# A change to a kernel

A Trainium2 kernel in raw Bass. Each change is traced through the code before it is run; then its result is given, and at the end why.

## The inputs

From the reference program:

~~~python
kernel_name = 'mk_vit_tower_postln_d1_tok_img768_r4_7d75a7'
~~~

The reference program's inputs, by name, type and shape:

~~~text
x: float32 [64, 3, 224, 224]
L0_tok_cls_token: float32 [1, 1, 192]
L0_tok_W: float32 [192, 6912]
L0_tok_b: float32 [192]
L0_attn_W_attn: float32 [192, 576]
L0_attn_b_attn: float32 [576]
L0_attn_W_proj: float32 [192, 192]
L0_attn_b_proj: float32 [192]
L0_ffn_ln1_g: float32 [192]
L0_ffn_ln1_b: float32 [192]
L0_ffn_qkv_w: float32 [576, 192]
L0_ffn_proj_w: float32 [192, 192]
L0_ffn_proj_b: float32 [192]
L0_ffn_ln2_g: float32 [192]
L0_ffn_ln2_b: float32 [192]
L0_ffn_gate_w: float32 [8, 192]
L0_ffn_gate_b: float32 [8]
L0_ffn_w1: float32 [8, 768, 192]
L0_ffn_b1: float32 [8, 768]
L0_ffn_w2: float32 [8, 192, 768]
L0_ffn_b2: float32 [8, 192]
~~~

## The kernel

This version passes the check below. Parts that the changes do not touch are left out, as marked.

~~~python
from contextlib import ExitStack
import numpy as np
import concourse.bass as bass
from concourse import mybir
F32 = mybir.dt.float32
I32 = mybir.dt.int32
ALU = mybir.AluOpType
ACT = mybir.ActivationFunctionType
AX_X = mybir.AxisListType.X
P = 128
BATCH, CHANNELS, SIDE = 64, 3, 224
IMGS = BATCH * CHANNELS
# ... lines 13 to 16 left out
BINS = 16
BIN = CROP * CROP // BINS
CHUNKS = BIN // 2 // P
DIM = 192
SEQ = BINS + 1
RECORDS = FREQ * FREQ
RECORD = CHANNELS * 2 * BATCH
HALF_BATCH = BATCH // 2
PARTS = 2 * CHANNELS
# ... lines 26 to 29 left out
TOKENS = BATCH * SEQ
HEADS, HEAD = 12, 16
KH = DIM // 2
HPH = HEADS // 2
UI = 8
UT = UI * SEQ
AUNITS = BATCH // UI
LANES = 4
LANE = P // LANES
HS = HPH * SEQ
SCALE = HEAD ** -0.5
EXPERTS, HIDDEN, TOPK = 8, 768, 2
HT = HIDDEN // P
REST = DIM - P
# ... lines 44 to 51 left out
def constants():
# ... lines 53 to 60 left out
    rec = (np.abs(kx) * FREQ + np.abs(ky)).reshape(BINS, BIN)
    sign = (ky * kx < 0).astype(np.int64).reshape(BINS, BIN)
    axis = ((ky == 0) | (kx == 0)).reshape(BINS, BIN)
    first = np.append(2 * np.arange(BIN // 2 - 1) + 1, 0)
# ... lines 65 to 67 left out
    first, second, fits = first[pairs], second[pairs], fits[:, pairs]
# ... lines 69 to 79 left out
    by_step = lambda a: a.reshape(BINS // 2, 2, CHUNKS, P).transpose(3, 0, 2, 1).reshape(P, 2 * BINS // 2 * CHUNKS)
# ... lines 81 to 87 left out
    swaps = np.stack([swap, 1 - swap], 1).astype(np.float32)
# ... lines 89 to 97 left out
    own_v = (np.arange(HS)[:, None] // SEQ == np.arange(DIM)[None, :] // HEAD % HPH).astype(np.float32)
    n = np.arange(P)
    e = np.arange(EXPERTS)
    return {"dft": dft, "rank_row": np.ascontiguousarray(rank_row), "swaps": swaps, "rank": rank, "causal": causal, "spread": spread, "own_v": own_v, "identity": np.eye(P, dtype=np.float32),
            "ring_pos": pe[1:].reshape(BINS // 2, 2, 1, DIM).repeat(BATCH, 2).transpose(1, 2, 0, 3).reshape(
                P, BINS // 2, DIM),
            "cls_pos": pe[None, 0],
            "own": (np.arange(KH)[:, None] // HEAD == np.arange(HPH)).astype(np.float32),
# ... lines 106 to 112 left out
def at_least(eng, sem, n):
    if not (isinstance(n, int) and n <= 0):
        eng.wait_ge(sem, n)
def pipeline(eng, step, first, loops, end):
    for t in range(first):
        step(t, t)
    for start, stop, unroll in loops:
        with eng.Fori(start // unroll, stop // unroll) as body:
            for j in range(unroll):
                step(body * unroll + j, start + j)
        first = stop
    for t in range(first, end):
        step(t, t)
# ... lines 126 to 128 left out
PASSES = 3
# ... lines 130 to 143 left out
def spectrum(nc, ctx, sem, xh, table, dft_in, power, w_tok, wt, wt_in, load_constants):
# ... lines 145 to 173 left out
    def last_channel(half, rows, cols):
        p, part = PASSES - 1, slice(half * 2 * HALF_BATCH, (half + 1) * 2 * HALF_BATCH)
        return (records[rows, cols, p, part],
                power[rows, p % R_BUFS].rearrange("p (k e) -> p k e", k=FREQ)[:, cols, part])
    def program_sync(sp):
        sp.sem_inc(root_room, R_GROUPS)
        def load(g, j):
            at_least(sp, fold_done, g - Y_RING + 1)
            at_least(sp, odd_fold, g - Y_RING + 1)
            sp.dma_start(img[:, j % Y_RING, :, :].rearrange("p h n -> p h n"),
                         xh[:, :, bass.ds(g * G_IMGS * SIDE, G_IMGS * SIDE)].rearrange("h p n -> p h n")
                         ).then_inc(img_in[j % Y_RING], 16)
        def part_of(p, lo, n, rows):
            sp.dma_start(records[rows, bass.ds(lo, n), p, :],
                         power[rows, p % R_BUFS].rearrange("p (k e) -> p k e", k=FREQ)[:, bass.ds(lo, n), :]
                         ).then_inc(stored[p], 16)
        def half_of(half):
            sp.dma_start(*last_channel(half, all_but_one, slice(0, FREQ))).then_inc(stored[PASSES - 1], 16)
            if half == 0:
                for cols in (slice(0, FREQ - 1), slice(FREQ - 1, FREQ)):
                    sp.dma_start(*last_channel(half, last_row, cols)).then_inc(stored[PASSES - 1], 16)
# ... lines 195 to 226 left out
    def program_pool(pool):
        def fold_group(g, j):
            pool.wait_ge(img_in[j % Y_RING], g // Y_RING * 16 + 16)
            at_least(pool, dft1_done, (g - FOLD_RING + 1) * UPG)
            pool.tensor_tensor(fold[:, j % FOLD_RING, 0], img[:, j % Y_RING, 0], img[:, j % Y_RING, 1], ALU.add
                               ).then_inc(fold_done, 1)
        def sum_group(g, j):
            pool.wait_ge(sq_done, UPG * (g + 1))
            at_least(pool, root_done, g - SS_RING + 1)
            for s in range(2):
                last = pool.tensor_tensor(ss[:, j % SS_RING, s], uv[:, j % UV_RING, s, :, 0:FREQ],
                                          uv[:, j % UV_RING, 1 - s, :, FREQ:PAIR], ALU.add)
            last.then_inc(ss_done, UPG)
        def step(t, j):
            if isinstance(t, int) and t == 0:
                pool.wait_ge(fold_done, 1)
            elif not isinstance(t, int) or t < GROUPS:
                fold_group(t, j)
            if not isinstance(t, int) or t >= SUM_LAG:
                sum_group(t - SUM_LAG, j - SUM_LAG)
        SUM_LAG = 3
        pipeline(pool, step, BODY_G, [(BODY_G, GROUPS, BODY_G)], GROUPS + SUM_LAG)
    def program_tensor(pe):
        pe.wait_ge(dft_in_s, 16)
        def first_dft(u, j):
# ... lines 252 to 255 left out
            for i in range(2):
                for chunk in range(2):
                    for part in range(2):
                        x0 = ((j % UPG) * 2 + i) * SIDE + chunk * HALF
                        col = chunk * PAIR + part * FREQ
                        last = pe.matmul(ps1[0:HALF, j % 2, i, col:col + FREQ],
                                         fold[:, j // UPG % FOLD_RING, part, x0:x0 + HALF],
                                         dft[:, part * FREQ:(part + 1) * FREQ], start=True, stop=True)
            last.then_inc(dft1_done, 1)
        def second_dft(u, j):
# ... lines 266 to 270 left out
            for part in range(2):
                last = pe.matmul(out[:, :, part * FREQ:(part + 1) * FREQ], dft[:, FREQ:PAIR],
                                 src[:, 1, :, (1 - part) * FREQ:(2 - part) * FREQ], start=True, stop=True)
            last.then_inc(dft2_done, 1)
        def step(t, j):
            if not isinstance(t, int) or t < UNITS:
                first_dft(t, j)
            if not isinstance(t, int) or t >= S2_LAG:
                second_dft(t - S2_LAG, j - S2_LAG)
        pipeline(pe, step, BODY_U, [(BODY_U, UNITS, BODY_U)], UNITS + S2_LAG)
    def program_scalar(act):
# ... lines 282 to 295 left out
        def root(g, j):
            act.wait_ge(ss_done, UPG * (g + 1))
            act.wait_ge(root_room, g + 1)
            out = R[:, bass.ds(g // PASS_GROUPS % R_BUFS, 1), bass.ds(g // HALF_GROUPS % 2, 1), :, :,
                    bass.ds(g % HALF_GROUPS * G_IMGS, G_IMGS)]
# ... lines 301 to 305 left out
        def step(t, j):
            dyn = not isinstance(t, int)
# ... lines 308 to 315 left out
        pipeline(act, step, BODY_U, [(BODY_U, UNITS, BODY_U)], UNITS + RT)
# ... lines 317 to 319 left out
    def program_vector(dve):
        def fold_columns(u, j):
# ... lines 322 to 324 left out
            for part, op in ((0, ALU.add), (1, ALU.subtract)):
                last = dve.tensor_tensor(folded[:, j % A_RING, part], near, far[:, j % 2], op)
# ... lines 327 to 332 left out
        def combine(u, j):
# ... lines 334 to 338 left out
            for part, op in ((0, ALU.subtract), (1, ALU.add)):
                last = dve.tensor_tensor(uv[:, j // UPG % UV_RING, part, i0:i0 + 2, :], even, odd[:, j % 2], op)
            last.then_inc(uv_done, 1)
        ODD = S2_LAG
        def step(t, j):
            if j % UPG == 0 and (not isinstance(t, int) or t + UPG < UNITS):
                fold_odd(t // UPG + 1, j // UPG + 1)
            if not isinstance(t, int) or t < UNITS:
                fold_columns(t, j)
            if not isinstance(t, int) or t >= ODD:
                combine(t - ODD, j - ODD)
        fold_odd(0, 0)
        dve.tensor_tensor(fold[:, 0, 0], img[:, 0, 0], img[:, 0, 1], ALU.add).then_inc(fold_done, 1)
        pipeline(dve, step, BODY_U, [(BODY_U, UNITS - BODY_U, BODY_U)], UNITS + ODD)
    return program_sync, program_pool, program_tensor, program_scalar, program_vector, stored, root_done
def tokens_of_rings(nc, ctx, sem, rank_row, swaps, index_in, a, table, raw, wt, wt_in, x_all, spare, W, xT, spectrum_done):
    ps = W["psum"]
    sb = lambda name, shape, dt=F32: ctx.enter_context(nc.sbuf_tensor(name, shape, dt))
    RING, SCALED, SWAPPED = 6, 3, 3
    rows = sb("rows", [P, RING, 2, RECORD])
    scaled = sb("scaled", [P, SCALED, 2, RECORD])
    points = W["tT_all"].rearrange("p a n -> p (a n)").rearrange("p (r c s h b) -> p r c s h b", r=SWAPPED, c=CHANNELS, s=2, h=2)
    in_normed = W["normed"].rearrange("p t e -> p (t e)")
    ends_scaled = in_normed[:, 0:2 * RECORD].rearrange("p (t e n) -> p t e n", t=2, e=2)
    patch = in_normed[:, 2 * RECORD:4 * RECORD].rearrange("p (t d s b) -> p t d s b", t=2, d=PARTS, s=2)
    tok = x_all[:, 0:BINS // 2, :]
    batchT = sb("batchT", [KH + 1, 2, 2, P])
    ends_of = [buf.rearrange("p (e n) -> p e n", e=2) for buf in (spare[:, 0:2 * RECORD], sb("ends", [P, 2 * RECORD])[:])]
    ends = lambda t: ends_of[t]
    q_all, k_own = W["q"], W["k_own"]
    ring_pos = W["z"].rearrange("p t e -> p (t e)")[:, 0:BINS // 2 * DIM].rearrange("p (q e) -> p q e", e=DIM)
    b_tok = sb("b_tok", [P, DIM])
    cls = sb("cls", [BATCH, DIM])
    cls_pos = sb("cls_pos", [BATCH, DIM])
    gathered = [sem(f"gathered{i}") for i in range(RING)]
    ends_in = [sem(f"ends_in{i}") for i in range(PATCHES)]
    patch_stored = [sem(f"patch_stored{i}") for i in range(2)]
    ends_scaled_done, patch_done = sem("ends_scaled_done"), sem("patch_done")
    scaled_done, points_done, points_used, tok_out = (
# ... lines 378 to 384 stand in the diff
    PATCH_AT = 1
    def by_pairs(eng, step):
# ... lines 387 to 393 stand in the diff
        for dst, src in ((ring_pos[:, :, :], a["ring_pos"]), (b_tok[:, :], a["b_tok"].to_broadcast([P, DIM])),
                         (cls[:, :], a["cls"].to_broadcast([BATCH, DIM])),
                         (cls_pos[:, :], a["cls_pos"].to_broadcast([BATCH, DIM]))):
            sp.dma_start(dst, src).then_inc(adds_in, 16)
        for t in range(PATCHES):
            sp.wait_ge(patch_done, 2 * (t + 1))
            sp.dma_start(table[RECORDS + t * P:RECORDS + (t + 1) * P, :],
                         patch[:, t % 2].rearrange("p d s b -> p (d s b)")).then_inc(patch_stored[t % 2], 16)
        ones = a["all_ones"].rearrange("(h p) n -> h (p n)", h=2)[:, 0:xT.shape[2]]
        sp.dma_start(xT[KH:KH + 1], ones[None, :, :]).then_inc(W["pads_set"], 16)
        sp.wait_ge(cls_set, 2)
        sp.dma_start(raw.rearrange("(b s) e -> b s e", s=SEQ)[:, 0, :], cls[:, :]).then_inc(cls_stored, 16)
    def store_tokens(sp):
        sp.wait_ge(tok_out, PAIRS)
        by_half = raw.rearrange("(b s) e -> b s e", s=SEQ)[:, 1:SEQ, :].rearrange("b (q h) e -> h b q e", h=2)
        for half in range(2):
            sp.dma_start(by_half[half], tok[half * BATCH:(half + 1) * BATCH, :, :]).then_inc(tok_stored, 16)
    def program_pool(pool):
        pool.wait_ge(index_in, 32)
        spectrum_done(pool)
        def patch_ends():
            for t in range(PATCHES):
                for e in range(2):
                    pool.indirect_dma_start(
                        out=ends(t)[:, e, :], out_offset=None, in_=table[0:RECORDS, :],
                        in_offset=bass.IndirectOffsetOnAxis(
                            ap=rank_row[:, 2 * STEPS + 2 * t + e, None], axis=0)).then_inc(ends_in[t], 16)
        def step(n, j):
            if j == PATCH_AT:
                patch_ends()
# ... lines 424 to 436 stand in the diff
        return buf[0:KH, :, 0:TOKENS].rearrange("p h (b s) -> p h s b", s=SEQ)[:, :, bass.ds(first, count), :]
    def lanes_at(first, count):
        return xT[0:KH].rearrange("p h (b s) -> p h s b", s=LANE)[:, :, bass.ds(first, count), :]
    def program_tensor(pe):
        pe.wait_ge(wt_in, 16 * CHANNELS)
        def turn(b, j):
            if isinstance(b, int) and b == 0:
                pe.wait_ge(W["in"], W["in_n"])
                pe.wait_ge(cls_set, 2)
                source, rows_of = cls, BATCH
            else:
                pe.wait_ge(tok_out, b)
                pe.wait_ge(batch_set, b)
                source, rows_of = tok[:, b - 1, :], P
            for h in range(2):
                last = pe.transpose(ps[0:KH, 2, h * P:h * P + rows_of], source[:, h * KH:(h + 1) * KH],
                                    W["identity"][0:rows_of, 0:rows_of])
            last.then_inc(turned, 1)
        def project(b, j):
            pe.wait_ge(batch_set, b + 1)
# ... lines 457 to 466 stand in the diff
            if q == 0 and chunk == CLS_TURN_AT:
                turn(0, 0)
            if q >= 1 and chunk == TURN_AT:
                turn(pair, q)
            if chunk == PROJECT_AT:
# ... lines 472 to 478 stand in the diff
                                     points[:, j % SWAPPED, c, s].rearrange("p h b -> p (h b)"), wt[:, c, s, chunk, :],
                                     start=(chunk == 0 and c == 0 and s == 0),
                                     stop=(chunk == CHUNKS - 1 and c == CHANNELS - 1 and s == 1))
            last.then_inc(points_used, 1)
        for n in range(STEPS):
            step(n, n, n // CHUNKS)
# ... lines 485 to 491 stand in the diff
                act.wait_ge(W["in"], W["in_n"])
            cls_batch = isinstance(b, int) and b == 0
            first, count = (0, 1) if cls_batch else (2 * b - 1, 2)
            n = count * BATCH
            act.wait_ge(turned, b + 1)
            part = ps[0:KH, 2, 0:2 * P].rearrange("p (h n) -> p h n", h=2)[:, :, 0:n]
            act.activation(lanes_at(first, count), part.rearrange("p h (s b) -> p h s b", b=BATCH), ACT.Copy)
            at_least(act, batch_mm, b)
            act.activation(batchT[0:KH, j % 2, :, 0:n], part, ACT.Copy).then_inc(batch_set, 1)
        def batch_q(b, j):
            cls_batch = isinstance(b, int) and b == 0
            first, count = (0, 1) if cls_batch else (2 * b - 1, 2)
            n = count * BATCH
            act.wait_ge(batch_mm, b + 1)
            part = ps[0:KH, 3, 0:2 * P].rearrange("p (h n) -> p h n", h=2)[:, :, 0:n]
            act.activation(by_position(q_all, first, count), part.rearrange("p h (s b) -> p h s b", b=BATCH), ACT.Copy
                           ).then_inc(q_out, 1)
        def scale_ends(t):
            act.wait_ge(ends_in[t], 32)
            at_least(act, patch_done, 2 * (t - 1))
            for e in range(2):
                act.activation(ends_scaled[:, t % 2, e, :].rearrange("p (d b) -> p d b", d=PARTS),
                               ends(t)[:, e, :].rearrange("p (d s b) -> p d s b", d=PARTS, s=2)[:, :, 1, :],
                               ACT.Identity, scale=swaps[:, 0, 2 * STEPS + 2 * t + e, None]).then_inc(ends_scaled_done, 1)
        def step(n, j, pair):
# ... lines 517 to 530 stand in the diff
            if chunk == Q_AT:
                batch_q(pair, q)
        act.wait_ge(index_in, 32)
        by_pairs(act, step)
        batch_copies(PAIRS, PAIRS)
        batch_q(PAIRS, PAIRS)
    def program_vector(dve):
        dve.memset(batchT[KH:KH + 1, :, 1, :], 1.0).then_inc(cls_set, 1)
        dve.wait_ge(index_in, 32)
# ... lines 540 to 547 stand in the diff
            dve.tensor_tensor(tok[:, bass.ds(q, 1), :], ps[:, j % 2, None, 0:DIM], ring_pos[:, bass.ds(q, 1), :], ALU.add
                              ).then_inc(tok_out, 1)
        def batch_k(b, h):
# ... lines 551 to 561 stand in the diff
                dve.wait_ge(ends_scaled_done, 2 * t + e + 1)
                dve.scalar_tensor_tensor(
                    out=patch[:, t % 2, :, e, :],
                    in0=ends(t)[:, e, :].rearrange("p (d s b) -> p d s b", d=PARTS, s=2)[:, :, 0, :],
                    scalar=swaps[:, 1, 2 * STEPS + 2 * t + e, None],
                    in1=ends_scaled[:, t % 2, e, :].rearrange("p (d b) -> p d b", d=PARTS),
                    op0=ALU.mult, op1=ALU.add).then_inc(patch_done, 1)
        def step(n, j, pair):
# ... lines 570 to 585 stand in the diff
            for h in range(2):
                if chunk == K_AT + h:
                    batch_k(pair, h)
        by_pairs(dve, step)
        finish(PAIRS - 1, PAIRS - 1)
        for h in range(2):
            batch_k(PAIRS, h)
    def done(eng):
        eng.wait_ge(cls_stored, 16)
        eng.wait_ge(tok_stored, 32)
        eng.wait_ge(turned, PAIRS + 1)
    return program_sync, program_pool, program_tensor, program_scalar, program_vector, done, store_tokens
def busy_work(pe, W, bank, count):
    wide = bank.rearrange("p (r n) -> p r n", n=P)
    for _ in range(count):
        pe.matmul(wide, W["identity"], W["all_ones"][:, None, :].to_broadcast([P, 4, P]), start=True, stop=True)
class Chain:
    def __init__(self, eng, sem, per):
        self.eng, self.sem, self.per = eng, sem, per
    def begin(self, item):
        self.base, self.n = item * self.per, 0
    def did(self, ins):
        self.n += 1
        return ins.then_inc(self.sem, 1)
    def wait(self):
        self.eng.wait_ge(self.sem, self.base + self.n)
    def end(self):
        assert self.n == self.per, self.n
def attention_buffers(sb, space):
    sizes = [AUNITS // 2 * UI * DIM, 2 * 2 * DIM, 4 * 2 * HEADS * SEQ, 2 * LANES * P, 2 * 2 * DIM]
    at = [sum(sizes[:n]) for n in range(6)]
# ... lines 617 to 629 left out
def inverse_root(pool, W, var, sem, done_before):
    pool.tensor_scalar(var, var, EPS, None, ALU.add).then_inc(sem, 1)
    pool.wait_ge(sem, done_before + 1)
    pool.tensor_tensor(var, var, W["minus_half"][:, :, None].to_broadcast([P, var.shape[1], 1]), ALU.pow
# ... lines 634 to 636 left out
        last = dve.bn_stats(st[:, t, :], x(t) if callable(x) else x[:, t, :])
# ... lines 638 to 640 left out
        last = dve.bn_aggr(mv[:, t, :], st[:, t, :])
    last.then_inc(sem, 1)
def normalise(dve, c, x, mv, out, powed, sem):
    dve.wait_ge(powed, 2 * (c + 1))
    for t in range(c * 3, c * 3 + 3):
        last = dve.tensor_scalar(out[:, t, :], x(t) if callable(x) else x[:, t, :], mv[:, t, 0:1], mv[:, t, 1:2], ALU.subtract, ALU.mult)
    last.then_inc(sem, 1)
def attention(sem, name, W, B, layer, raw, x_all, ready):
    S = lambda n: sem(f"{name}_{n}")
    psum = W["psum"]
    xT, q, k_own, v_own, v, s, mx, rs = W["xT"], W["q"], W["k_own"], B["v_own"], B["v"], B["s"], B["mx"], B["rs"]
# ... lines 652 to 656 left out
    SCORE_BANK, TURN_BANK, VALUE_BANK, V_BANK, BACK_BANK, OWN_BANK = 0, 1, 2, 3, 3, 4
# ... lines 658 to 671 left out
    def images_of(c):
        first, last = [min(BATCH, n * TC // SEQ) for n in (c, c + 1)]
        return first, BATCH if c == NC - 1 else last
    def spread_k(eng, c, h, source):
        first, last_img = images_of(c)
        n = (last_img - first) * SEQ
        return eng.tensor_tensor(k_own[:, h, :, first * SEQ:last_img * SEQ], source[:, None, :].to_broadcast([KH, HPH, n]),
                                 W["own"][:, :, None].to_broadcast([KH, HPH, n]), ALU.mult)
# ... lines 680 to 690 left out
    def qk_complete(eng):
        if L1:
            eng.wait_ge(q_act, NC * 2)
            eng.wait_ge(k_dve, NC * 2)
        else:
            eng.wait_ge(W["q_out"], BINS // 2 + 1)
            eng.wait_ge(W["k_out"], 2 * (BINS // 2 + 1))
# ... lines 698 to 726 left out
    def program_pool(pool):
# ... lines 728 to 735 left out
        for c in range(NC):
            pool.wait_ge(stat1, 2 * (c + 1))
            var = mv[:, c * 3:c * 3 + 3, 1:2]
            if not L1:
                root = both_roots[:, c * 3:c * 3 + 3, :]
                pool.tensor_scalar(root, var, 1.0 + EPS, EPS * EPS, ALU.mult, ALU.add).then_inc(pow0, 1)
                pool.wait_ge(pow0, 2 * c + 1)
                pool.tensor_tensor(root, root, W["minus_half"][:, :, None].to_broadcast([P, 3, 1]), ALU.pow).then_inc(pow0, 1)
            inverse_root(pool, W, var, pow1, 2 * c)
            if L1:
                pool.wait_ge(z_done, 3 * (c + 1))
                part = slice(c * 3, c * 3 + 3)
                pool.tensor_tensor(x_all[:, part, :], z[:, part, :], x_all[:, part, :], ALU.add).then_inc(twice, 1)
    def program_tensor(pe):
# ... lines 750 to 790 left out
        def scores(u):
            if u == 0:
                qk_complete(pe)
# ... lines 794 to 796 left out
            for g in range(2):
                for h in range(2):
                    for r in range(LANES):
                        first = image(u, g, r) * SEQ
                        last = pe.matmul(psum[r * LANE:(r + 1) * LANE, SCORE_BANK, (g * 2 + h) * HS:(g * 2 + h + 1) * HS],
                                         q[:, h, first:first + LANE], k_own[:, h, :, first:first + SEQ],
                                         start=True, stop=True)
            last.then_inc(sc_mm, 1)
        def p_transposes(u):
            pe.wait_ge(exped, u + 1)
            at_least(pe, pT_done, u)
            for n in range(LANES):
                last = pe.transpose(psum[0:HS, TURN_BANK, n * P:(n + 1) * P],
                                    s[:, u % 4, n * HPH:(n + 1) * HPH, :].rearrange("p h t -> p (h t)"), W["identity"])
# ... lines 811 to 826 left out
        def o_transposes(u):
# ... lines 828 to 830 left out
            for n in range(LANES):
                last = pe.transpose(psum[0:KH, BACK_BANK, n * P:(n + 1) * P],
                                    o[:, u % 2, n * HPH:(n + 1) * HPH, :].rearrange("p h d -> p (h d)"), W["identity"])
# ... lines 834 to 839 left out
            at_least(pe, z_done, t - 3)
            for h in range(2):
                last = pe.matmul(psum[:, OUT_BANK + t % 4, 0:DIM], xT[0:KH + h, h, t * P:(t + 1) * P],
                                 W["wp"][0:KH + h, h, :], start=(h == 0), stop=(h == 1))
            last.then_inc(proj, 1)
        def t_transposes(c):
            pe.wait_ge(normed, c + 1)
            at_least(pe, tT_done, 2 * c)
            for h in range(2):
                for i in range(3):
                    last = pe.transpose(psum[0:KH, h, i * P:(i + 1) * P],
                                        W["normed"][:, c * 3 + i, h * KH:(h + 1) * KH], W["identity"])
            last.then_inc(t_tr, 1)
        def router_logits(c):
            pe.wait_ge(tT_done, 2 * (c + 1))
            for t in range(c * 3, c * 3 + 3):
                for h in range(2):
                    last = pe.matmul(psum[:, 2, t * EXPERTS:(t + 1) * EXPERTS], W["tT"][:, h, t * P:(t + 1) * P],
                                     W["gate"][:, h, :], start=(h == 0), stop=(h == 1))
            last.then_inc(W["logits_mm"], 1)
        if L1:
            spare = psum[:, V_BANK, :]
            x_transposes(0)
            busy_work(pe, W, spare, 1)
            x_transposes(1)
            busy_work(pe, W, spare, 1)
            projections(0)
            x_transposes(2)
            busy_work(pe, W, spare, 1)
            projections(1)
# ... lines 870 to 876 stand in the diff
        out_projection(0)
        values(G - 1)
        o_transposes(G - 3)
        out_projection(1)
        out_projection(2)
        o_transposes(G - 2)
        out_projection(3)
        o_transposes(G - 1)
        for t in range(4, TT):
            out_projection(t)
        if not L1:
            busy_work(pe, W, psum[:, V_BANK, :], 1)
        else:
            pe.wait_ge(less, G)
            pe.wait_ge(o_done, G)
            pe.wait_ge(pT_done, G)
            for c in range(NC + 1):
                if c == 0:
                    busy_work(pe, W, psum[:, V_BANK, :], 1)
                if c < NC:
                    t_transposes(c)
                if c == 0:
                    busy_work(pe, W, psum[:, V_BANK, :], 2)
                if c >= 1:
                    router_logits(c - 1)
    def program_scalar(act):
        act.wait_ge(W["in"], W["in_n"])
        def copy_xT(c):
            for h in range(2):
                act.wait_ge(x_tr, 2 * c + h + 1)
                for at, img, count, pos, n in lane_parts(c):
                    last = act.activation(lanes[:, h, img:img + count, pos:pos + n],
                                          psum[0:KH, X_BANK + h, at:at + count * n].rearrange("p (b s) -> p b s", s=n),
                                          ACT.Identity, scale=W["g1"][:, h:h + 1], bias=W["b1"][:, h:h + 1])
# ... lines 911 to 921 left out
        def exponent(u):
            act.wait_ge(less, u + 1)
            act.activation(s[:, u % 4], s[:, u % 4], ACT.Exp, scale=SCALE).then_inc(exped, 1)
# ... lines 925 to 928 left out
        def copy_oT(u):
            act.wait_ge(o_tr, u + 1)
            turned = psum[0:KH, BACK_BANK, 0:LANES * P].rearrange("p (g h r t) -> p h g r t", g=2, h=2, r=LANES)
            for h in range(2):
                last = act.activation(
                    xT[0:KH, h, u * UT:(u + 1) * UT].rearrange("p (g r t) -> p g r t", g=2, r=LANES),
                    turned[:, h, :, :, 0:SEQ], ACT.Copy)
# ... lines 936 to 944 left out
        if L1:
            for c in range(NC):
                act.wait_ge(t_tr, c + 1)
                for h in range(2):
                    act.activation(W["tT"][:, h, c * TC:(c + 1) * TC], psum[0:KH, h, 0:TC], ACT.Identity,
                                   scale=W["g2"][:, h:h + 1], bias=W["b2"][:, h:h + 1]).then_inc(tT_done, 1)
    def program_vector(dve):
# ... lines 952 to 965 left out
        def mask_and_max(u):
# ... lines 967 to 969 left out
            if not L1:
                dve.tensor_tensor(s[:, u % 4], scores, W["causal"][:, None, :].to_broadcast([P, 2 * HEADS, SEQ]), ALU.add
# ... lines 972 to 976 left out
            dve.tensor_tensor(s[:, u % 4], scores, mx[:, u, :, None].to_broadcast([P, 2 * HEADS, SEQ]), ALU.subtract
                              ).then_inc(less, 1)
        def sums(u):
            dve.wait_ge(exped, u + 1)
            dve.tensor_reduce(rs[:, u, :], s[:, u % 4], AX_X, ALU.add).then_inc(summed, 1)
            dve.wait_ge(summed, 2 * u + 1)
            dve.reciprocal(rs[:, u, :], rs[:, u, :]).then_inc(summed, 1)
        def share_out(u):
# ... lines 985 to 987 left out
            dve.tensor_tensor(o[:, u % 2], psum[:, value_bank(u), 0:2 * DIM].rearrange("p (h d) -> p h d", d=HEAD),
                              rs[:, u, :, None].to_broadcast([P, 2 * HEADS, HEAD]), ALU.mult).then_inc(o_done, 1)
        def place_v(u):
            dve.wait_ge(own_mm, u + 1)
            for r in range(0, LANES, 2):
                last = dve.tensor_tensor(v_own[u // (G // 2)][:, u % (G // 2), r:r + 2],
                                         psum[0:HS, OWN_BANK + r:OWN_BANK + r + 2, 0:2 * DIM].rearrange(
                                             "p r (g e) -> p r g e", g=2),
                                         W["own_v"][:, None, None, :].to_broadcast([HS, 2, 2, DIM]), ALU.mult)
            last.then_inc(v_done, 1)
        by_units([(1, mask_and_max), (2, sums), (1, place_v), (3, share_out)])
        def twice_normalised(c):
            dve.wait_ge(pow0, 2 * (c + 1))
            for t in range(c * 3, c * 3 + 3):
                last = dve.tensor_scalar(W["normed"][:, t, :], z[:, t, :], mv[:, t, 0:1], both_roots[:, t, :], ALU.subtract, ALU.mult)
            last.then_inc(xin_done, 1)
        for c in range(NC + 1):
            if c < NC:
                if not L1:
                    dve.wait_ge(raw_in[c], 32 if c == NC - 1 else 16)
                for t in range(c * 3, c * 3 + 3):
                    dve.wait_ge(proj, t + 1)
                    dve.tensor_tensor(z[:, t, :], psum[:, OUT_BANK + t % 4, 0:DIM], x_all[:, t, :], ALU.add
# ... lines 1011 to 1022 left out
    def added(eng):
        eng.wait_ge(z_done, TT)
    def done(eng):
        eng.wait_ge(normed, NC)
        if L1:
            eng.wait_ge(tT_done, 2 * NC)
            eng.wait_ge(twice, NC)
    return program_sync, program_pool, program_tensor, program_scalar, program_vector, added, done
def experts(nc, ctx, sem, W, x_all, xs, results, out, attention_done):
# ... lines 1032 to 1052 left out
    count = sb("count", [P, EXPERTS])
# ... lines 1054 to 1095 left out
    def by_tiles(eng, parts):
        lags = max(lag for lag, _ in parts)
        def step(n, j):
            for lag, f in parts:
                if not isinstance(n, int) or lag <= n < MT + lag:
                    f(n - lag, (j - lag) % U)
        first = 2 * U
        pipeline(eng, step, first, [(first, MT, U)], MT + lags)
    def load_choice(eng, k):
        for j in range(4):
            eng.wait_ge(y_sent[j], 16 * (MT // 4))
        at = k * TPAD
        for c in range(NC):
            full = min((c + 1) * 3, SHARE_T)
            eng.dma_start(back[:, c * 3:full, k, :],
                          results[at + c * TC:at + full * P, :].rearrange("(t p) e -> p t e", p=P)).then_inc(back_in[c], 16)
        eng.dma_start(back[0:TAIL, SHARE_T, k, :], results[at + SHARE_T * P:at + TOKENS, :]).then_inc(back_in[NC - 1], 16)
# ... lines 1113 to 1115 left out
    def expert_of(i, engine):
        return nc.values_load(tile_expert[0:1, bass.ds(i, 1)], engines=[engine], min_val=0, max_val=EXPERTS - 1,
# ... lines 1118 to 1132 left out
    def program_pool(pool):
# ... lines 1134 to 1138 left out
        pool.tensor_tensor(numbered[:, :, :, :], numbered[:, :, :, :],
                           W["row_number"][:, :, :, None].to_broadcast([P, TOPK, TT, MT]), ALU.mult).then_inc(numbers_set, 1)
        def gather_rows(i):
            at_least(pool, x_tr, i - 3)
            pool.indirect_dma_start(out=rowin[:, i % 4, :], out_offset=None, in_=xs, in_offset=bass.IndirectOffsetOnAxis(
                ap=token_at[:, i, None], axis=0)).then_inc(row_in[i % 4], 16)
        def scatter_results(i):
            pool.wait_ge(y_done, i + 1)
            pool.indirect_dma_start(out=results, out_offset=bass.IndirectOffsetOnAxis(
# ... lines 1148 to 1158 left out
    def program_tensor(pe):
        attention_done(pe)
        pe.wait_ge(W["in"], W["in_n"])
        busy_work(pe, W, psum[:, 3, :], 3)
# ... lines 1163 to 1165 left out
        for ahead in range(TT):
            later = TT - ahead
            last = pe.matmul(psum[:, 1, (ahead + 1) * EXPERTS:(TT + 1) * EXPERTS].rearrange("p (t e) -> p t e", t=later),
                             W["all_ones"], both[:, ahead, None, :].to_broadcast([P, later, EXPERTS]),
# ... lines 1170 to 1175 left out
        busy_work(pe, W, psum[:, 6, :], 6)
# ... lines 1177 to 1186 left out
        busy_work(pe, W, psum[:, 6, :], 4)
# ... lines 1188 to 1193 left out
        def hidden(i, j):
# ... lines 1195 to 1201 left out
            for m in range(HT):
                part = slice(m % 2 * REST, (m % 2 + 1) * REST)
                last = pe.matmul(block_of(m), w1_now[part, j % 2, HIDDEN + m // 2 * P:HIDDEN + (m // 2 + 1) * P],
                                 rowT[part, j % 2, 1, :], start=False, stop=(m >= HT - 2))
                if m >= HT - 2:
                    last.then_inc(h_mm, 1)
        def results(i, j):
            e = expert_of(i, mybir.EngineType.PE)
            if isinstance(i, int) and i == 0:
# ... lines 1211 to 1213 left out
            for m in range(HT):
                last = pe.matmul(psum[:, 6 + j % 2, 0:DIM], hT[:, j % 2, m * P:(m + 1) * P],
                                 w2[:, bass.ds(e, 1), m, :].rearrange("p a n -> p (a n)"),
# ... lines 1217 to 1226 left out
        busy_work(pe, W, psum[:, 0, :], 2)
# ... lines 1228 to 1235 left out
    def program_scalar(act):
# ... lines 1237 to 1242 left out
        def copy_rowT(i, j):
            act.wait_ge(x_tr, i + 1)
            at_least(act, h_mm, 2 * (i - 1))
            for k in range(2):
                act.activation(rowT[:, j % 2, k, :], psum[:, 0, k * P:(k + 1) * P], ACT.Identity,
                               scale=W["g2_rows"][:, k:k + 1], bias=W["be2_rows"][:, k:k + 1]).then_inc(rowT_done, 1)
# ... lines 1249 to 1258 left out
        for k in range(TOPK):
            for t in range(TT):
                last = act.activation(diag[:, k, t, :], W["identity"], ACT.Copy, scale=share[:, t, k:k + 1])
# ... lines 1262 to 1269 left out
    def program_vector(dve):
# ... lines 1271 to 1276 left out
        c.did(dve.tensor_tensor(logits[:, :, :], psum[:, 2, 0:TT * EXPERTS].rearrange("p (t e) -> p t e", t=TT),
                                W["gate_b"][:, None, :].to_broadcast([P, TT, EXPERTS]), ALU.add))
# ... lines 1279 to 1290 left out
        for k in range(TOPK):
            last = dve.tensor_tensor(pick[:, k], W["iota"][:, None, 0:EXPERTS].to_broadcast([P, TT, EXPERTS]),
                                     topf[:, :, k, None].to_broadcast([P, TT, EXPERTS]), ALU.is_equal)
        c.did(last)
        c.wait()
        c.did(dve.tensor_tensor(both[:, 0:TT, :], pick[:, 0], pick[:, 1], ALU.add))
# ... lines 1297 to 1300 left out
        c.did(dve.tensor_scalar(den[:, :], e21[:, :], 1.0, None, ALU.add))
# ... lines 1302 to 1304 left out
        c.did(dve.tensor_tensor(share[:, :, 1], e21[:, :], share[:, :, 0], ALU.mult))
        c.wait()
        for k in range(TOPK):
            dve.tensor_tensor(weighted[:, k], pick[:, k], share[:, :, k, None].to_broadcast([P, TT, EXPERTS]),
                              ALU.mult).then_inc(sh, 1)
        dve.wait_ge(sh, TOPK)
        dve.tensor_tensor(cw[:, :, :], weighted[:, 0], weighted[:, 1], ALU.add).then_inc(cw_set, 1)
        dve.wait_ge(route_mm, 1)
        c.did(dve.tensor_copy(count[:, :], psum[:, 1, TT * EXPERTS:(TT + 1) * EXPERTS]))
        c.wait()
        c.did(dve.tensor_tensor(over[:, :, :], count[:, :, None].to_broadcast([P, EXPERTS, TT]),
                                W["multiples"][:, None, :].to_broadcast([P, EXPERTS, TT]), ALU.is_gt))
        c.wait()
        c.did(dve.tensor_reduce(tiles[:, :], over[:, :, :], AX_X, ALU.add))
        c.wait()
        c.did(dve.tensor_tensor(upto[:, :, :], tiles[:, None, :].to_broadcast([P, EXPERTS, EXPERTS]), W["not_past"],
                                ALU.mult))
        c.wait()
        c.did(dve.tensor_reduce(end[:, :], upto[:, :, :], AX_X, ALU.add))
        c.wait()
        dve.tensor_tensor(start[:, :], end[:, :], tiles[:, :], ALU.subtract).then_inc(sh, 1)
        dve.tensor_tensor(past[:, :, :], end[0:1, None, :].to_broadcast([1, MT, EXPERTS]),
                          W["iota"][0:1, 0:MT, None].to_broadcast([1, MT, EXPERTS]), ALU.is_le).then_inc(sh, 1)
        dve.wait_ge(sh, TOPK + 2)
        dve.tensor_reduce(tile_f[:, :], past[:, :, :], AX_X, ALU.add).then_inc(sh, 1)
        dve.scalar_tensor_tensor(out=place[:, :, :], in0=start[:, None, :].to_broadcast([P, TT, EXPERTS]),
                                 scalar=float(P), in1=psum[:, 1, 0:TT * EXPERTS].rearrange("p (t e) -> p t e", t=TT),
                                 op0=ALU.mult, op1=ALU.add).then_inc(sh, 1)
        dve.wait_ge(sh, TOPK + 4)
        dve.tensor_scalar(tile_f[:, :], tile_f[:, :], float(EXPERTS - 1), None, ALU.min).then_inc(sh, 1)
        for k in range(TOPK):
            dve.tensor_tensor(picked[:, k], pick[:, k], place[:, :, :], ALU.mult).then_inc(sh, 1)
        dve.wait_ge(sh, 5 + 2 * TOPK)
        dve.tensor_reduce(slot_f[:, :, :], picked[:, :, :, :], AX_X, ALU.add).then_inc(sh, 1)
        dve.tensor_copy(tile_expert[:, :], tile_f[:, :]).then_inc(slot_done, 1)
        dve.wait_ge(sh, 6 + 2 * TOPK)
        c.did(dve.tensor_scalar(in_tiles[:, :, :], slot_f[:, :, :], 1.0 / P, None, ALU.mult))
        c.wait()
        c.end()
        dve.tensor_tensor(reached[:, :, :, :], W["iota"][:, None, None, 0:MT + 1].to_broadcast([P, TOPK, TT, MT + 1]),
                          in_tiles[:, :, :, None].to_broadcast([P, TOPK, TT, MT + 1]), ALU.is_le).then_inc(reach_set, 1)
        dve.tensor_scalar(place_f[:, :, :], slot_f[:, :, :], float(P), None, ALU.add).then_inc(placed, 1)
        dve.wait_ge(reach_set, 1)
        dve.tensor_reduce(in_tiles[:, :, :], reached[:, :, :, :], AX_X, ALU.add).then_inc(placed, 1)
        dve.wait_ge(placed, 2)
        dve.scalar_tensor_tensor(out=place_f[:, :, :], in0=in_tiles[:, :, :], scalar=-float(P), in1=place_f[:, :, :],
                                 op0=ALU.mult, op1=ALU.add).then_inc(placed, 1)
# ... lines 1352 to 1354 left out
        for piece in range(HERE_PIECES):
            some = slice(piece * per, (piece + 1) * per)
            dve.tensor_tensor(here[:, :, some, :], W["iota"][:, None, None, :].to_broadcast([P, TOPK, per, P]),
                              place_f[:, :, some, None].to_broadcast([P, TOPK, per, P]), ALU.is_equal).then_inc(here_set, 1)
        dve.wait_ge(inverse_mm, 1)
        found = psum[:, INVERSE_BANK, 0:MT]
        dve.tensor_scalar(token_f[:, :], found, float(TPAD), -float(TPAD), ALU.is_gt, ALU.mult).then_inc(sh, 1)
        dve.scalar_tensor_tensor(out=row_f[:, :], in0=found, scalar=0.0, in1=W["spare_row"], op0=ALU.is_equal, op1=ALU.mult
                                 ).then_inc(sh, 1)
        dve.wait_ge(sh, 8 + 2 * TOPK)
        dve.scalar_tensor_tensor(out=token_f[:, :], in0=found, scalar=-1.0, in1=token_f[:, :], op0=ALU.add, op1=ALU.add
                                 ).then_inc(sh, 1)
        dve.scalar_tensor_tensor(out=row_f[:, :], in0=found, scalar=-1.0, in1=row_f[:, :], op0=ALU.add, op1=ALU.add
# ... lines 1368 to 1375 left out
        def place_w1(i, j):
            e = expert_of(i, mybir.EngineType.DVE)
            at_least(dve, g_done, 2 * (i - 1))
            dve.tensor_copy(w1_now[:, j % 2, None, :], w1[:, bass.ds(e, 1), :]).then_inc(w1_set, 1)
# ... lines 1380 to 1395 left out
INPUTS = ["dft", "rank_row", "swaps", "ring_pos", "cls_pos", "causal", "spread", "own_v", "identity", "own", "before", "all_ones", "iota", "row_number", "spare_row",
          "multiples", "not_past", "x", "cls", "w_tok", "b_tok",
          "wqk0", "wv0", "bqk0", "bv0", "wp0", "bp0", "wqk1", "wv1", "wp1", "bp1",
          "g1", "be1", "g2", "be2", "gate", "gate_b", "w1", "w2", "b2", "g2_rows", "be2_rows"]
def build(nc, a, out):
# ... lines 1401 to 1405 left out
    with ExitStack() as ctx:
        sem = lambda name: ctx.enter_context(nc.semaphore(name))
        rank_row = ctx.enter_context(nc.sbuf_tensor("rank_row", list(a["rank_row"].shape), I32))
        swaps = ctx.enter_context(nc.sbuf_tensor("swaps", list(a["swaps"].shape), F32))
        index_in, wt_in = sem("index_in"), sem("wt_in")
        power = ctx.enter_context(nc.sbuf_tensor("power", [P, R_BUFS, FREQ * 2 * BATCH], F32))
        again = power[:].rearrange("p u n -> p (u n)")
        K_SIZE = HEADS * TOKENS
        W1_SIZE, W2_SIZE = EXPERTS * W1_COLS, EXPERTS * HT * DIM
        WT_SIZE = CHANNELS * 2 * CHUNKS * DIM
        WT_AT = R_BUFS * FREQ * 2 * BATCH - WT_SIZE
        k_own = again[0:KH, 0:K_SIZE].rearrange("p (a h t) -> p a h t", a=2, t=TOKENS)
# ... lines 1418 to 1425 left out
        def constant(name, shape, *, source=None, broadcast=False):
            buf = sb(f"c_{name}", shape)
            src = a[source or name]
            loads.append((buf[:], src.to_broadcast(shape) if broadcast else src))
            return buf[:]
        shared = {}
        for name, shape in (("identity", [P, P]), ("own", [KH, HPH]), ("before", [P, P]), ("all_ones", [P, P]),
# ... lines 1433 to 1451 left out
        def load_constants(sp):
            sp.dma_start(rank_row[:, :], a["rank_row"]).then_inc(index_in, 16)
            sp.dma_start(swaps[:, :, :], a["swaps"]).then_inc(index_in, 16)
# ... lines 1455 to 1459 left out
        def spectrum_done(eng):
            eng.wait_ge(root_done, GROUPS)
            for s in stored[:-1]:
                eng.wait_ge(s, STORES)
            eng.wait_ge(stored[-1], 96)
        psum = ctx.enter_context(nc.psum_tensor("psum", [P, 8, 512], F32))
# ... lines 1466 to 1468 left out
        xT, q = sb("xT", [KH + 1, 2, BATCH * LANE]), sb("q", [KH, 2, TPAD])
        shared.update(psum=psum, minus_half=minus_half[:, :], fills_set=fills_set, pads_set=pads_set,
                      tT=tT_all[0:KH], tT_all=tT_all[:], normed=sb("normed", [P, TT, DIM]),
                      z=sb("z", [P, TT, DIM]), xT=xT, q=q, k_own=k_own, q_out=sem("q_out"), k_out=sem("k_out"), logits_mm=sem("logits_mm"),
# ... lines 1473 to 1477 left out
        with ExitStack() as second:
            rings = tokens_of_rings(nc, second, sem, rank_row, swaps, index_in, a, table, raw, wt, wt_in, x_all, again[:, K_SIZE:WT_AT], layers[0], xT,
# ... lines 1480 to 1533 left out
def kernel(**inputs):
# ... lines 1535 to 1537 left out
    x = np.roll(i["x"], (BATCH // 2, CHANNELS // 2), axis=(0, 1))
# ... lines 1539 to 1545 left out
    arrays = dict(
        const,
        x=np.stack([x[:HALF], x[:HALF - 1:-1]]).reshape(2, HALF, IMGS * SIDE),
        cls=i["L0_tok_cls_token"].reshape(1, DIM), w_tok=w_tok.transpose(3, 0, 1, 2, 4), b_tok=i["L0_tok_b"][None],
# ... lines 1550 to 1565 left out
    out = nc.dram_tensor("out_0", (BATCH, SEQ, DIM), F32, kind="ExternalOutput").ap()
    build(nc, aps, out)
    return _run(nc, [feed], core_ids=[0]).results[0]["out_0"]
~~~

## The check

Each version is built for the chip and then run in the instruction-level simulator with its race detector on. The run must end, and the outputs must be finite and agree with the reference within bounds. A version can fail by a data race, a semaphore race, a deadlock, NaN or inf, wrong values, a read of memory that it has not written, or a refusal by the build. The simulator fills memory that was never written with NaN and refuses most reads of bytes that still belong to an earlier tile. The race detector takes semaphore waits and drains, with what follows from them, as order. Queue order serves between TensorE's matmuls and transposes, except in the row-tile case below; on another engine it does not order a compute instruction's write after an earlier compute instruction's read, whatever the distance. It also counts as data races, when nothing orders them, two engines on one PSUM bank and 32-partition quadrant, reads included; two matmuls from different row tiles of one tiling mode into one bank and quadrant; and two Pool instructions in which different Q7 cores both read or both write the same 16 partitions, the cores being counted from each operand's start partition. A wait on an engine's compute instruction covers its earlier compute instructions. Most reads of SBUF or PSUM bytes last written under another tensor's name are refused, padding included.

## Change 1, to the kernel above

~~~diff
--- before.py
+++ after.py
@@ -378,7 +378,8 @@
         sem("scaled_done"), sem("points_done"), sem("points_used"), sem("tok_out"))
     tok_stored = sem("tok_stored")
     adds_in, adds_set, cls_set, cls_stored = sem("adds_in"), sem("adds_set"), sem("cls_set"), sem("cls_stored")
-    turned, batch_set, batch_mm = sem("turned"), sem("batch_set"), sem("batch_mm")
+    turned, batch_set, batch_mm, last_k, last_half = [
+        sem(n) for n in ("turned", "batch_set", "batch_mm", "last_k", "last_half")]
     q_out, k_out = W["q_out"], W["k_out"]
     PAIRS = BINS // 2
     STEPS = PAIRS * CHUNKS
@@ -387,7 +388,7 @@
         def pair(q, jq):
             for chunk in range(CHUNKS):
                 step(q * CHUNKS + chunk, jq * CHUNKS + chunk, q)
-        pipeline(eng, pair, 2, [(2, PAIRS, 2)], PAIRS)
+        pipeline(eng, pair, 2, [(2, PAIRS - 2, 2)], PAIRS)
     FINISH_AT, TURN_AT, COPY_AT, PROJECT_AT, K_AT, Q_AT, CLS_TURN_AT = 2, 3, 5, 6, 7, 8, 3
     def program_sync(sp):
         spectrum_done(sp)
@@ -424,13 +425,13 @@
             if j == PLAIN:
                 for s in patch_stored:
                     pool.wait_ge(s, 16 * PATCHES // 2)
-            at_least(pool, points_done, n - RING + 1)
+            at_least(pool, points_done, 2 * (n - RING + 1))
             for half in range(2):
                 pool.indirect_dma_start(
                     out=rows[:, j % RING, half, :], out_offset=None,
                     in_=table[0:RECORDS if j < PLAIN else ROWS, :],
                     in_offset=bass.IndirectOffsetOnAxis(ap=rank_row[:, 2 * j + half, None], axis=0)
-                ).then_inc(gathered[j % RING], 16)
+                ).then_inc(last_half if n == STEPS - 1 and half == 1 else gathered[j % RING], 16)
         for n in range(STEPS):
             step(n, n)
     def by_position(buf, first, count):
@@ -457,10 +458,13 @@
             at_least(pe, q_out, b)
             at_least(pe, k_out, 2 * b)
             n = BATCH if isinstance(b, int) and b == 0 else P
-            for t in range(4):
+            at_end = isinstance(b, int) and b == PAIRS
+            for t in ((2, 3, 0, 1) if at_end else range(4)):
                 for h in range(2):
                     last = pe.matmul(ps[0:KH, 3 + t // 2, t % 2 * P:t % 2 * P + n], W["wqk"][0:KH + h, h, t * KH:(t + 1) * KH],
                                      batchT[0:KH + h, j % 2, h, 0:n], start=(h == 0), stop=(h == 1))
+                if at_end and t == 3:
+                    last.then_inc(last_k, 1)
             last.then_inc(batch_mm, 1)
         def step(n, j, pair):
             q, chunk = j // CHUNKS, j % CHUNKS
@@ -472,7 +476,7 @@
                 project(pair, q)
             if chunk == 0:
                 at_least(pe, tok_out, pair - 1)
-            pe.wait_ge(points_done, n + 1)
+            pe.wait_ge(points_done, 2 * (n + 1))
             for c in range(CHANNELS):
                 for s in range(2):
                     last = pe.matmul(ps[:, q % 2, 0:DIM],
@@ -485,7 +489,7 @@
         turn(PAIRS, PAIRS)
         busy_work(pe, W, ps[:, 7, :], 1)
         project(PAIRS, PAIRS)
-        busy_work(pe, W, ps[:, 7, :], 3)
+        busy_work(pe, W, ps[:, 7, :], 1)
     def program_scalar(act):
         def batch_copies(b, j):
             if isinstance(b, int) and b == 0:
@@ -517,14 +521,16 @@
             if isinstance(n, int) and j == PATCH_AT:
                 for t in range(PATCHES):
                     scale_ends(t)
-            act.wait_ge(gathered[j % RING], n // RING * 32 + 32)
-            at_least(act, points_done, n - SCALED + 1)
+            at_end = isinstance(n, int) and n == STEPS - 1
+            act.wait_ge(gathered[j % RING], n // RING * 32 + (16 if at_end else 32))
+            at_least(act, points_done, 2 * (n - SCALED + 1))
             for half in range(2):
-                last = act.activation(scaled[:, j % SCALED, half, :].rearrange("p (d s b) -> p d s b", d=PARTS, s=2),
+                if at_end and half == 1:
+                    act.wait_ge(last_half, 16)
+                act.activation(scaled[:, j % SCALED, half, :].rearrange("p (d s b) -> p d s b", d=PARTS, s=2),
                                       rows[:, j % RING, half, :].rearrange("p (d s b) -> p d s b", d=PARTS, s=2
                                                                            )[:, :, ::-1, :], ACT.Identity,
-                                      scale=swaps[:, 0, bass.ds(2 * n + half, 1)])
-            last.then_inc(scaled_done, 1)
+                                      scale=swaps[:, 0, bass.ds(2 * n + half, 1)]).then_inc(scaled_done, 1)
             q, chunk = j // CHUNKS, j % CHUNKS
             if chunk == COPY_AT:
                 batch_copies(pair, q)
@@ -540,8 +546,9 @@
         dve.wait_ge(W["in"], W["in_n"])
         dve.wait_ge(adds_in, 64)
         dve.tensor_tensor(cls[:, :], cls[:, :], cls_pos[:, :], ALU.add).then_inc(cls_set, 1)
-        dve.tensor_tensor(ring_pos[:, :, :], ring_pos[:, :, :], b_tok[:, None, :].to_broadcast([P, BINS // 2, DIM]),
-                          ALU.add).then_inc(adds_set, 1)
+        dve.scalar_tensor_tensor(out=ring_pos[:, :, :], in0=ring_pos[:, :, :], scalar=1.0,
+                                 in1=b_tok[:, None, :].to_broadcast([P, BINS // 2, DIM]), op0=ALU.mult, op1=ALU.add
+                                 ).then_inc(adds_set, 1)
         dve.wait_ge(adds_set, 1)
         def finish(q, j):
             dve.wait_ge(points_used, (q + 1) * CHUNKS)
@@ -551,11 +558,20 @@
             cls_batch = isinstance(b, int) and b == 0
             first, count = (0, 1) if cls_batch else (2 * b - 1, 2)
             n = count * BATCH
-            dve.wait_ge(batch_mm, b + 1)
+            if isinstance(b, int) and b == PAIRS:
+                dve.wait_ge(last_k, 1)
+            else:
+                dve.wait_ge(batch_mm, b + 1)
             part = ps[0:KH, 4, h * P:h * P + n].rearrange("p (s b) -> p s b", b=BATCH)
-            dve.tensor_tensor(by_position(k_own[:, h], first, count),
-                              part[:, None, :, :].to_broadcast([KH, HPH, count, BATCH]),
-                              W["own"][:, :, None, None].to_broadcast([KH, HPH, count, BATCH]), ALU.mult).then_inc(k_out, 1)
+            if isinstance(b, int) and b == PAIRS:
+                dve.tensor_tensor(by_position(k_own[:, h], first, count),
+                                  part[:, None, :, :].to_broadcast([KH, HPH, count, BATCH]),
+                                  W["own"][:, :, None, None].to_broadcast([KH, HPH, count, BATCH]), ALU.mult).then_inc(k_out, 1)
+            else:
+                for head in range(HPH):
+                    last = dve.tensor_scalar(by_position(k_own[:, h], first, count)[:, head], part, W["own"][:, head, None],
+                                             None, ALU.mult)
+                last.then_inc(k_out, 1)
         def join_ends(t):
             at_least(dve, patch_stored[t % 2], t // 2 * 16)
             for e in range(2):
@@ -570,16 +586,16 @@
             if isinstance(n, int) and j == PATCH_AT:
                 for t in range(PATCHES):
                     join_ends(t)
-            dve.wait_ge(scaled_done, n + 1)
             at_least(dve, points_used, n - SWAPPED + 1)
             for half in range(2):
+                dve.wait_ge(scaled_done, 2 * n + half + 1)
                 kept, other = [buf.rearrange("p (c a s b) -> p c a s b", c=CHANNELS, a=2, s=2)
                                for buf in (rows[:, j % RING, half, :], scaled[:, j % SCALED, half, :])]
                 for a in range(2):
                     last = dve.scalar_tensor_tensor(out=points[:, j % SWAPPED, :, :, half, a * HALF_BATCH:(a + 1) * HALF_BATCH],
                                                     in0=kept[:, :, a], scalar=swaps[:, 1, bass.ds(2 * n + half, 1)],
                                                     in1=other[:, :, a], op0=ALU.mult, op1=ALU.add)
-            last.then_inc(points_done, 1)
+                last.then_inc(points_done, 1)
             q, chunk = j // CHUNKS, j % CHUNKS
             if q >= 1 and chunk == FINISH_AT:
                 finish(pair - 1, q - 1)
@@ -870,7 +886,7 @@
             projections(2)
         else:
             pe.wait_ge(W["pads_set"], 17)
-            qk_complete(pe)
+            pe.wait_ge(W["q_out"], BINS // 2 + 1)
         by_units([(1, scores), (0, project_v), (1, own_values), (2, p_transposes), (3, values), (4, o_transposes)], G + 1)
         p_transposes(G - 1)
         values(G - 2)
~~~

### Trace

1. Hunks in order.
 - H1: semaphores `last_k` and `last_half`.
 - H2: the `by_pairs` loop ends at `PAIRS - 2`.
 - H3: the Pool wait on `points_done` is doubled, and the last half-gather increments `last_half`.
 - H4: `project(PAIRS)` runs t in order 2, 3, 0, 1 with a `last_k` increment (banks 4, then 3).
 - H5: the PE `points_done` wait is doubled.
 - H6: closing `busy_work` falls from 3 to 1 (bank 7).
 - H7: Scalar waits and increments per half.
 - H8: `ring_pos` add as `scalar_tensor_tensor`.
 - H9: `batch_k` becomes six `tensor_scalar`, or the old op for the last batch behind `last_k`.
 - H10: Vector `scaled_done`/`points_done` per half.
 - H11: in `attention`, `qk_complete(pe)` becomes a wait on `q_out` alone.

2. Sizes. `BINS` = 16, so `PAIRS` = 8. `CROP` is in an unprinted line, but `K_AT + 1 = 8` must occur as a chunk. CROP² / 4096 chunks then fits 192, giving `CHUNKS` = 9 and `STEPS` = 72. RING = 6, SCALED = SWAPPED = 3.

3. H2: does the split keep the ring indices? Pairs 0 and 1 are static. The loop runs body 1 and 2 with static indices 2 and 3, for pairs 2 to 5. Pairs 6 and 7 are static. Pair 4, chunk 0: n = 36, j = 18; both are 0 mod 6 and mod 3. The parity of `q` matches for `ps[:, q % 2]` and `batchT[j % 2]`. Pairs 6 and 7 have n = j = 54 to 71, so the `isinstance(n, int) and j == PATCH_AT` branch fires only at n = 1. With n = 71 now an int, `at_end` can be true on Scalar. The index split is consistent.

4. H3 and H7, the gather of step 71. Slot 71 % 6 = 5 has had 11 earlier uses, 352 increments. Half 0 adds 16, so 368 is exactly `71 // 6 * 32 + 16`. Could half 1 fill that count early? No: it increments `last_half`, and Scalar runs `act.wait_ge(last_half, 16)` before the half 1 activation. Each of the two semaphores then has a single transfer in flight, which suits the Trainium skill's warning that a DMA's engines post their increments separately and only the full count means the data landed. Other steps still wait for 32 per use.

5. Doubled counts. Vector increments `points_done` once per half, on its a = 1 instruction, and that covers a = 0.
 - Pool at n = 6 waits for 2, both halves of step 0. At n = 71 it waits for 132, through step 65, the previous user of slot 5.
 - Scalar at n = 3 waits for 2, step 0, the previous user of `scaled` slot 0. At n = 71 it waits for 138, through step 68.
 - PE at n waits for 2(n + 1), both halves of n.
 All readers of `points_done` shown in this phase were scaled by two.

6. `scaled_done`: each Scalar activation increments it. Vector waits for 2n + half + 1; for n = 0 that is 1 then 2, for n = 71 143 then 144. Does Vector read `rows` half 1 only after the gather? Its wait for 144 covers an activation that itself followed `last_half`. The `points` slot wait `points_used >= n - 2` stays ahead of both halves. No cycle appears: Vector half 0 needs Scalar half 0, which needs only older points.

7. H4: the accumulation groups. For each t, h = 0 starts and h = 1 stops before another t begins, so clearing a bank's bits interrupts no open group. t = 2, 3 write bank 4 columns 0 and 128; t = 0, 1 write bank 3. `last_k` sits on t = 3, h = 1, which covers both k matmul pairs. `batch_mm` goes to 9 on t = 1. Vector reads bank 4 while PE writes bank 3, and the Trainium skill ties a collision to the same bank and quadrant, so these do not meet. The earlier readers of these banks are drained by `q_out >= 8` and `k_out >= 16`, which `project(8)` waits for.

8. H9: shapes. `by_position` yields [96, 6, count, 64]; `[:, head]` leaves [96, count, 64]. `part` is [96, count, 64], with count 1 for b = 0. `W["own"][:, head, None]` is [96, 1] fp32, a legal pointer scalar. There is one PSUM tensor input and an SBUF output, all from partition 0. The products equal those of the broadcast multiply. Only head 5 increments `k_out`, once per h, so the total stays 18; a wait on it covers heads 0 to 4. Writes of different heads are disjoint.

9. H8: `ring_pos * 1.0 + b_tok` is the same sum. The in-place access has identical patterns, both inputs are in SBUF, and `adds_set` still rises once. H6 removes only dummy matmuls to bank 7; no wait goes with them.

10. H11: does PE now reach bank 4 or `k_own` before Vector's `batch_k(8)`? The removed wait was `k_out >= 18`. After `q_out >= 9`, unit 0 runs `project_v`; its body is not printed, but V_BANK is 3, whose last reader is `batch_q(8)`, covered by `q_out`. It works from `xT`, written by Scalar before that `q_out` increment, and from pads under `pads_set`. Next to run is `(1, scores)`, and `scores(0)` begins with `if u == 0: qk_complete(pe)`, which waits for both counts. `own_values`, which fills banks 4 to 7, has the same lag and stands after `scores` in the list, so bank 4 is written only after `k_out` reaches 18.

11. Could Scalar's copy of v, now earlier, hit memory that Vector still uses? When `q_out` is 9, `project(8)` has run, after `turn(8)` waited for `tok_out` 8, so all of Vector's point steps and `finish(7)` are over, and `k_out` 16 was also reached. Only `batch_k(8)` remains, touching bank 4, `own` and `k_own`. The layout of v is in left-out lines; nothing printed places it on `k_own`, which scores need live.

12. Vector no longer waits for `batch_mm` 9. What does it next write that the q matmuls read? Its printed attention work starts with `mask_and_max`, on scores that follow `qk_complete`, hence after `q_out`. That closes the dropped edge.

13. Weighing: no fault was found. The riskiest access is the early `project_v` with the `k_out` wait moved; `qk_complete(pe)` in `scores(0)` closes it ahead of `k_own` and bank 4. The split last gather is closed by `last_half`. The remaining risk lies in the unprinted body of `project_v` and the buffer layout. The forecast is a pass.

Verdict before the run: it passes the check (chance of passing: 88 in 100).

### Result

The version passed the check. It also gave the right result on a Trainium2 chip.

## Why change 1 passed

A near version deadlocked:

~~~text
DeadlockException: Deadlock detected!
simulate(): machine quiescent with 41 timeline(s) still parked — deadlock:
  core 0 I-1170: parked on SemWait { wait: SyncWait { sync_type: semaphore, id: 178, ant_name: Some("a0_stat1"), wait_mode: sem_ge_imm, wait_value: Some(2), wait_reg: None }, receive_overhead_ns: 35 }
  core 0 I-2323: parked on SemWait { wait: SyncWait { sync_type: semaphore, id: 144, ant_name: Some("points_done"), wait_mode: sem_ge_imm, wait_value: Some(144), wait_reg: None }, receive_overhead_ns: 29 }
[cut]
~~~

From that version to this one:

~~~diff
--- before.py
+++ after.py
@@ -389,5 +389,5 @@
             for chunk in range(CHUNKS):
                 step(q * CHUNKS + chunk, jq * CHUNKS + chunk, q)
-        pipeline(eng, pair, 2, [(2, PAIRS, 2)], PAIRS)
+        pipeline(eng, pair, 2, [(2, PAIRS - 2, 2)], PAIRS)
     FINISH_AT, TURN_AT, COPY_AT, PROJECT_AT, K_AT, Q_AT, CLS_TURN_AT = 2, 3, 5, 6, 7, 8, 3
     def program_sync(sp):
~~~

The fragile place is the last gather. Pool runs `for n in range(STEPS)` in plain Python, so at n = 71 it sends half 1's 16 to `last_half` whatever the other engines do. `gathered[5]` therefore ends at 11 × 32 + 16 = 368.

Scalar must ask for 368, then for `last_half` 16. It does so only if `at_end = isinstance(n, int) and n == STEPS - 1` is true. Scalar's n comes through `by_pairs`, and `(2, PAIRS - 2, 2)` leaves pairs 6 and 7 static, so n = 71 is an integer there.

The near version had `(2, PAIRS, 2)`. Pair 7 then ran inside the loop, n was not an `int`, `at_end` was false, and Scalar asked `gathered[5]` for 384, which no instruction supplies. Without Scalar's activations `scaled_done` stays short, Vector does not complete step 71, and `points_done` stops below 144. The message prints a wait on `points_done` for 144, matching `pe.wait_ge(points_done, 2 * (n + 1))` at n = 71; `a0_stat1` is likely parked downstream. Scalar's own parked wait is in the cut part, so it is likely, not shown.

The rule comes from the code: where a special case moves an increment to another semaphore, the producer and the consumer that waits for that increment must take the same special case.

The trace in hindsight. The forecast was right. Steps 3 and 4 decided it: step 3 found that n = 71 becomes an integer on Scalar, and step 4 matched 368 and `last_half` to the Pool increments. The trace did not say that the old loop bound would deadlock, but its reasons close that risk. Step 2 inferred 72 steps from a constant in a left-out line; the printed wait value 144 = 2 × 72 agrees. Steps 10 to 12 rested partly on bodies that are left out, such as `project_v` and `by_units`, and on an unprinted buffer layout. The pass settles those doubts for the simulator, and the separate chip run gave the right result.

To carry over. When a special last iteration is guarded by `isinstance(n, int)`, check that each engine that must take the case reaches that iteration outside its dynamic loop, and recount the semaphore total on both sides.
